# A change to a kernel

A Trainium2 kernel in raw Bass. Each change is traced through the code before it is run; then its result is given, and at the end why.

## The inputs

From the reference program:

~~~python
kernel_name = 'mk_decoder_preln_d2_seqx_r8_962f89'
~~~

The reference program's inputs, by name, type and shape:

~~~text
x: float32 [16, 64, 128]
ctx_1024: float32 [16, 64, 128]
mask_Bx1x1xS2_fk0: float32 [16, 1, 1, 64]
L0_attn_Wq: float32 [128, 128]
L0_attn_Wk: float32 [32, 128]
L0_attn_Wv: float32 [32, 128]
L0_attn_Wp: float32 [128, 128]
L0_attn_q_gain: float32 [16]
L0_xattn_Wq: float32 [128, 128]
L0_xattn_bq: float32 [128]
L0_xattn_Wk: float32 [128, 128]
L0_xattn_bk: float32 [128]
L0_xattn_Wv: float32 [128, 128]
L0_xattn_bv: float32 [128]
L0_xattn_Wo: float32 [128, 128]
L0_xattn_bo: float32 [128]
L0_ffn_gate_w: float32 [128, 8]
L0_ffn_w1: float32 [8, 128, 512]
L0_ffn_w2: float32 [8, 512, 128]
L0_ffn_w3: float32 [8, 128, 512]
L1_attn_Wqk_w: float32 [256, 128]
L1_attn_Wqk_b: float32 [256]
L1_attn_Wv_w: float32 [128, 128]
L1_attn_Wv_b: float32 [128]
L1_attn_Wn_w: float32 [16, 128]
L1_attn_Wn_b: float32 [16]
L1_attn_Wo_w: float32 [128, 128]
L1_attn_Wo_b: float32 [128]
L1_ffn_w1: float32 [128, 512]
L1_ffn_b1: float32 [512]
L1_ffn_w2: float32 [512, 128]
L1_ffn_b2: float32 [128]
~~~

## The kernel

This version passes the check below. Parts that the changes do not touch are left out, as marked.

~~~python
from contextlib import ExitStack
import numpy as np
import concourse.bass as bass
from concourse import mybir
F32 = mybir.dt.float32
BF16 = mybir.dt.bfloat16
I32 = mybir.dt.int32
ALU = mybir.AluOpType
ACT = mybir.ActivationFunctionType
X = mybir.AxisListType.X
P = 128
D = 128
BATCH, SEQ = 16, 64
NT = BATCH * SEQ // P
NQ = NT // 2
H, HD, NG, NR = 16, 8, 4, 4
# ... lines 17 to 19 left out
MAGIC = 1.5 * 2.0 ** 23
LN_EPS = 1e-5
RMS_EPS = float(np.finfo(np.float32).eps)
AUG = HD + 1
OW = H * AUG
# ... lines 25 to 27 left out
DEEP = 3
# ... lines 29 to 40 left out
JOBS = [(j[0], int(j[1])) for j in (
# ... lines 42 to 58 left out
OUT_BANK = {"A": "AC", "B": "AC", "D": "Op"}
def stages():
    st = {}
    def add(name, i, engine, cost, after, bank=None, emptied_by=()):
        st[name, i] = (engine, cost, [a for a in after if a and a[1] >= 0], bank, emptied_by)
    where = {j: n for n, j in enumerate(JOBS)}
    a_jobs, d_jobs = ([n for n, (L, _) in enumerate(JOBS) if L == k] for k in "AD")
    for n, (L, t) in enumerate(JOBS):
        def before(name, n=n):
            return name, n - DEEP
        A, masked = L == "A", L != "D"
        k = a_jobs.index(n) if A else 0
        x_from = {"A": None, "B": ("update", where["A", t]), "D": ("comb", t)}[L]
# ... lines 72 to 74 left out
        add("front", n, "vector", 1.68 if A else 0.38, [("rstd", n), before("xT"), k >= 4 and ("rotB", a_jobs[k - 4])])
        add("xT", n, "tensor", 0.1, [("front", n), before("proj"), before("projv")], "Mp", [("xTin", n)])
        add("xTin", n, "scalar", 0.32, [("xT", n), before("proj"), before("projv")])
        filled = n > 0 and ("turn" if JOBS[n - 1][0] == "A" else "proj", n - 1)
        if A:
            add("proj", n, "tensor", 0.1, [("xTin", n), k >= 4 and ("values", a_jobs[k - 4])], "Mp", [("qkvout", n)])
            add("qkvout", n, "scalar", 0.72, [("proj", n), k >= 2 and ("rotB", a_jobs[k - 2])])
            add("rotA", n, "vector", 0.57, [("qkvout", n)])
# ... lines 83 to 85 left out
        else:
            add("bias", n, "pool", 0.45, [("front", n), ("params", 0)])
            add("proj", n, "tensor", 0.45 if L == "B" else 0.9, [("xTin", n), filled], "Qp", [("take", n)])
        if L == "D":
            add("projv", n, "tensor", 0.22, [("proj", n), before("values")], "Mp", [("add", n)])
            add("add", n, "vector", 0.34, [("projv", n)])
            add("nexp", n, "scalar", 0.3, [("add", n), d_jobs.index(n) >= 4 and ("norm", d_jobs[d_jobs.index(n) - 4])])
        add("take", n, "scalar", {"A": 1.45, "B": 0.66, "D": 3.46}[L],
            [("turn" if A else "proj", n), before("scores"), before("again")])
        add("scores", n, "tensor", {"A": 1.34, "B": 0.8, "D": 1.05}[L],
            [("take", n), L == "B" and ("tkin", 2 * (t // 4)), L == "B" and ("tkin", 2 * (t // 4) + 1)], "Sp", [("shift", n)])
        add("shift", n, "vector", 1.33 if masked else 1.25, [("scores", n), before("values"), before("maxT")])
        if masked:
            add("maxT", n, "tensor", 0.22, [("shift", n)], "Mp", [("qadd", n)])
# ... lines 100 to 113 stand in the diff
        add("tk", i, "tensor", 1.6, [("textin", i // 2 * 2), ("textin", i // 2 * 2 + 1), ("params", 0)], f"FU{i % 2}", [("tkin", i)])
        add("tkin", i, "scalar", 2.84, [("tk", i)])
        add("tv", i, "tensor", 0.45, [("textin", i), ("params", 0)], "Mp", [("tvin", i)])
        add("tvin", i, "vector", 0.45, [("tv", i)])
    add("params", 0, "vector", 0.2, [("front", where["A", 1])])
    add("tnorm", 0, "pool", 1.75, [("tsum", 0)])
    add("tnorm2", 0, "vector", 0.45, [("tnorm", 0)])
    for i in range(NQ):
        add("text", i, "tensor", 0.25, [], "Mp", [("textin", i)])
        add("textin", i, "scalar", 0.42, [("text", i)])
        add("tn", i, "vector", 0.5, [("tnorm2", 0), ("tnT", i - 1)])
        add("tnT", i, "tensor", 0.22, [("tn", i)], "Mp", [("tnin", i)])
        add("tnin", i, "scalar", 0.42, [("tnT", i)])
    for q in range(NQ):
        add("pstats", q, "vector", 1.0, [("update", where["B", 2 * q + i]) for i in range(2)])
        add("prstd", q, "pool", 0.74, [("pstats", q)])
        add("pnorm", q, "vector", 0.65, [("prstd", q)])
        add("pT", q, "tensor", 0.22, [("pnorm", q)], "Qp", [("pTin", q)])
        add("pTin", q, "scalar", 0.42, [("pT", q), ("logits", q - 2)])
# ... lines 133 to 147 left out
    for u in range(UNITS):
        g = UNIT[u][0]
        add("W", u, "sp", 0.8, [("table", g), ("down", u - WB)])
        add("X", u, "sp", 0.8, [("table", g)] + [("scat", i) for i in range(2 * NT) if GROUP[i // 2] == g] + [("xgT", u - WB)])
        add("xgT", u, "tensor", 0.1, [("X", u)], "Mp", [("xgTin", u)])
# ... lines 153 to 188 left out
    for name, i in sorted(st):
# ... lines 190 to 192 left out
    for s in st:
        st[s][2][:] = [a for a in st[s][2] if a in st]
    return st, turn_of
def plan():
    st, turn_of = stages()
    followers, path = {}, {}
    for s, (_, _, after, _, _) in st.items():
        for a in after:
            followers.setdefault(a, []).append(s)
    missing = {s: len(followers.get(s, ())) for s in st}
    stack = [s for s in st if not missing[s]]
    while stack:
        s = stack.pop()
        path[s] = st[s][1] + LATENCY[st[s][0]] + LANDING.get(s[0], 0.0) + max((path[f] for f in followers.get(s, ())), default=0.0)
        for a in st[s][2]:
# ... lines 208 to 210 left out
    urgency = {s: path[s] + URGENCY.get(s[0], 0) for s in st}
# ... lines 212 to 214 left out
    missing = {s: len(st[s][2]) for s in st}
    for s in st:
        if not missing[s]:
            ready[st[s][0]].append(s)
    free_at = {"vector": 12.0, "scalar": 6.0, "tensor": 13.0, "pool": 9.0, "sp": 9.0}
    full, empties = {}, {}
    waiting = set(turn_of.values()) | set(turn_of)
    for s, (_, _, _, bank, emptied_by) in st.items():
# ... lines 223 to 229 stand in the diff
        for event in sorted(e for e in events if e[0] == now):
            events.remove(event)
            s = event[2]
            if not s:
                continue
            for filler in empties.get(s, ()):
                for bank in banks(filler):
                    full[bank] -= 1
            for f in followers.get(s, ()):
                missing[f] -= 1
                if not missing[f]:
                    ready[st[f][0]].append(f)
        for e in engines:
            can = [s for s in ready[e] if not any(full.get(k) for k in banks(s)) and turn_of.get(s) not in waiting] if free_at[e] <= now else []
            if can:
# ... lines 245 to 248 left out
                if st[s][3]:
                    for bank in banks(s):
                        full[bank] = len(st[s][4])
                free_at[e] = now + st[s][1]
                events += [(free_at[e], 1, ()), (free_at[e] + LATENCY[e] + LANDING.get(s[0], 0.0), 0, s)]
    assert sum(s in st for o in order.values() for s in o) == len(st)
    return order
def build(nc, d, out):
    ctx = ExitStack()
    with ctx:
        def sb(name, shape, dt=F32):
            return ctx.enter_context(nc.sbuf_tensor(name, shape, dt))
        def sem(name):
            return ctx.enter_context(nc.semaphore(name))
# ... lines 263 to 276 left out
        ident, emask = const(P), const(4)
# ... lines 278 to 284 left out
        params = sb("params", [P, d["params"].shape[1]])
        param = carve(params)
        w_out, b_out = {}, {}
        w_q, w_k, w_v, b_q, b_k, b_v = {}, {}, {}, {}, {}, {}
        for L, n in (("B", D), ("D", D + H)):
# ... lines 290 to 303 left out
        alphas = sb("alphas", [P, 4])
        inv_alphas = sb("inv_alphas", [P, 4])
        alpha20 = sb("alpha20", [P, 20])
        cgain, sgain = sb("cgain", [P, 20, HD]), sb("sgain", [P, 20, HD])
# ... lines 308 to 311 left out
        textv = sb("textv", [P, NT, H, AUG])
# ... lines 313 to 319 left out
        small = sb("small", [P, 4])
# ... lines 321 to 323 left out
        xnT = sb("xnT", [P, DEEP, P])
        xintT = sb("xintT", [P, DEEP, P], BF16)
        qkv = sb("qkv", [P, 2, 160])
        vn = sb("vn", [P, DEEP, D + H])
        sq = sb("sq", [P, 2, 20, HD])
# ... lines 329 to 331 left out
        qn, m1, m2 = (sb(n, [P, 20, HD]) for n in ("qn", "m1", "m2"))
        gav = sb("gav", [P, 4, 1])
        qkpad = sb("qkpad", [P, 2, 24, 16])
        mpad = sb("mpad", [P, 2, H, 16])
        vtok = sb("vtok", [P, 4, NG, AUG])
        qT = sb("qT", [P, DEEP, 2, P])
        keys = sb("keys", [P, DEEP, 2, 4, P])
        pT = sb("pT", [P, DEEP, H, 64])
        rden = sb("rden", [P, H])
# ... lines 341 to 347 stand in the diff
        xall = sb("xall", [P, NT, D])
        xallT = sb("xallT", [P, 2, 2, P])
        xg = sb("xg", [P, WB, D])
        xgT = sb("xgT", [P, 2, P])
        th = sb("th", [P, NB, 256])
# ... lines 353 to 372 left out
        mult = by_group("mult", lambda n, _: [P, 2, n], shared=False)
# ... lines 374 to 388 left out
        ha, hi_, hn, g0, g1, hd = (shared[:, 1024 * i:1024 * i + 1024].rearrange("p (k n) -> p k n", k=2) for i in range(6))
        fo = sb("fo", [P, 2 * D])
        hq = sb("hq", [P, FC, 256])
        b1x = sb("b1x", [P, FC])
        quarter = sb("quarter", [P, 1])
# ... lines 394 to 402 stand in the diff
        scattered = [sem(f"scattered{g}") for g in range(NGRP)]
        gathered = [sem(f"gathered{t}") for t in range(NT)]
        stored = sem("stored")
        before_ready, cleared = sem("before_ready"), sem("cleared")
        presets, step, pool_step = sem("presets_done"), sem("dve_step"), sem("pool_step")
        wabs_ready, alpha_mm, tern_ready = sem("wabs_ready"), sem("alpha_mm"), sem("tern_ready")
        tsum_ready, tnorm_ready, tn_ready = sem("tsum_ready"), sem("tnorm_ready"), sem("tn_ready")
        mask_loaded, tk_mm, tk_in, tv_mm, tv_in = (sem(n) for n in ("mask_loaded", "tk_mm", "tk_in", "tv_mm", "tv_in"))
# ... lines 411 to 417 stand in the diff
        Z = {n: sem("Z_" + n) for n in "b1_ready var_ready rstd_ready xn_ready xT_mm xT_in h_mm h_in node_ready f_ready gelu_ready mixed hq_ready out_mm fin".split()}
        kind = [L for L, _ in JOBS]
        tile = [t for _, t in JOBS]
        order = plan()
        def nth(n, kinds):
            return sum(k in kinds for k in kind[:n])
# ... lines 424 to 426 left out
        block = ctx.enter_context(nc.Block())
        @block.sync
        def _(sp):
            sp.dma_start(params_a[:, :], d["params_a"]).then_inc(dma_param_a, 16)
            sp.dma_start(text[:, :, :], d["ctx"].rearrange("(t p) n -> p t n", p=P)).then_inc(dma_text, 16)
            sp.dma_start(params[:, :], d["params"]).then_inc(dma_param, 16)
            sp.dma_start(mask_row[:, :], d["mask"]).then_inc(mask_loaded, 16)
            sp.wait_ge(presets, PRESETS)
            for g in range(NGRP):
                sp.dma_start(d["xg"][g].rearrange("(p c r) n -> p c (r n)", p=P, c=2 * max(SIZE)),
                             zeros[:, :].unsqueeze(1).to_broadcast([P, 2 * max(SIZE), 512])).then_inc(cleared, 16)
# ... lines 438 to 465 left out
        def _(pool):
# ... lines 467 to 474 left out
            nc.gpsimd.memset(qkpad[:, :, 16:24, AUG:AUG + 1], -1.0).then_inc(presets, 1)
# ... lines 476 to 487 left out
            def add_out_bias(n):
# ... lines 489 to 491 left out
                nc.gpsimd.tensor_tensor(x[:, t, :], x[:, t, :], b_out[kind[n]], ALU.add).then_inc(S["biased"], 1)
# ... lines 493 to 518 left out
            def rms_power(n):
                i = nth(n, "A")
                pool.wait_ge(S["rms_ready"], i + 1)
                power(rms[:, i % 2, 1, :], rms[:, i % 2, 0, :], minus_half).then_inc(S["rms_in"], 1)
# ... lines 523 to 543 left out
        def _(pe):
            mm, tr = nc.tensor.matmul, nc.tensor.transpose
            reader = {}
            def fill(bank, *readers):
                for r in reader.get(bank, ()):
                    pe.wait_ge(*r)
                reader[bank] = readers
# ... lines 551 to 554 left out
            mm(Mp[:, 0:4], ones[:, :], wabs[:, :], start=True, stop=True).then_inc(alpha_mm, 1)
# ... lines 556 to 576 left out
            def turn_rows(u):
                pe.wait_ge(xg_loaded[u % WB], 16 * (u // WB + 1))
                fill("Mp", (C["xgT_in"], u + 1))
                tr(Mp[:, 0:P], xg[:, u % WB, :], ident).then_inc(C["xgT_mm"], 1)
            def rank(g):
                fill("Mp", (C["rank_took"], g + 1))
# ... lines 583 to 585 left out
                mm(Mp[:, 0:n], before_b[:, :], hot_b[g][:, :], start=True, stop=False, skip_group_check=True)
                for s_ in range(1, SIZE[g]):
                    mm(Mp[:, s_ * E:n], ones_b[:, :], hot_b[g][:, 0:n - s_ * E], start=False, stop=s_ == SIZE[g] - 1,
                       skip_group_check=True)
                for t in range(SIZE[g]):
                    ins = mm(Mp[:, n:n + E], ones_b[:, :], hot_b[g][:, t * E:t * E + E], start=t == 0, stop=t == SIZE[g] - 1,
                             skip_group_check=True)
                ins.then_inc(C["rank_mm"], 1)
            def turn_x(n):
                fill("Mp", (S["xT_in"], n + 1))
                pe.wait_ge(S["xn_ready"], n + 1)
                if kind[n] == "A":
                    ins = tr(Mp[:, 0:P], xint[:, n % DEEP, :], ident)
                else:
                    ins = tr(Mp[:, 0:P], xn[:, n % DEEP, :], ident)
                ins.then_inc(S["xT_mm"], 1)
            def project(n):
                L, b = kind[n], n % DEEP
                pe.wait_ge(S["xT_in"], n + 1)
                if L == "A":
                    if n == 0:
                        pe.wait_ge(tern_ready, 3)
                    fill("Mp", (S["qkv_in"], nth(n, "A") + 1))
                    mm(Mp[:, 0:192], xintT[:, b, :], tern[:, 0:192], start=True, stop=True).then_inc(S["proj_mm"], 1)
                    return
                fill("Qp", (S["took"], n + 1))
                pe.wait_ge(dma_param, 16)
                for c in range(2):
                    ins = mm(Qp[:, c * P:c * P + P], w_q[L][:, c * P:c * P + P], xnT[:, b, :], start=True, stop=True)
                if L == "D":
                    for c in range(2):
                        ins = mm(Qp[:, 256 + c * P:256 + c * P + P], w_k[L][:, c * P:c * P + P], xnT[:, b, :],
                                 start=True, stop=True)
                ins.then_inc(S["proj_mm"], 1)
# ... lines 620 to 626 stand in the diff
                pe.wait_ge(text_in, 2 * half + 2)
                pe.wait_ge(dma_param, 16)
                pe.wait_ge(mask_loaded, 16)
                mm(FU[:, c, :], w_k["B"][:, c * P:c * P + P],
                   textT[:, 4 * half:4 * half + 4, :].rearrange("p t n -> p (t n)"), start=True, stop=False)
                mm(FU[:, c, :], mask_row[0:1, 0:P], mask_row[0:1, P + 512 * half:P + 512 * half + 512], start=False, stop=True)\
                    .then_inc(tk_mm, 1)
            def text_values(i):
                fill("Mp", (tv_in, i + 1))
                pe.wait_ge(text_in, i + 1)
                pe.wait_ge(dma_param, 16)
                for j in range(2):
                    ins = mm(Mp[:, j * P:j * P + P], textT[:, 2 * i + j, :], w_v["B"], start=True, stop=True)
                ins.then_inc(tv_mm, 1)
            def turn(n):
                b = n % DEEP
                fill("Qp", (S["took"], n + 1))
                pe.wait_ge(S["rotated"], nth(n, "A") + 1)
                for c in range(3):
                    ins = tr(Qp[:, c * P:c * P + P], qkpad[:, nth(n, "A") % 2, 8 * c:8 * c + 8, :].rearrange("p s c -> p (s c)"), ident)
                ins.then_inc(S["turn_mm"], 1)
            def key(n, c):
                if kind[n] == "B":
                    return keyT[:, c, :, tile[n] * P:tile[n] * P + P]
                return keys[:, n % DEEP, 0 if kind[n] == "A" else c, :, :]
            def by_query(n, first):
                b = n % DEEP
                for c in range(2):
                    for a in range(2):
                        o = slice(64 * a, 64 * a + 64)
                        for r in range(2):
                            rows = slice(64 * r, 64 * r + 64)
                            ins = mm(Sp2[o, r, 256 * c:256 * c + 256], qT[rows, b, c, o], key(n, c)[rows, :, o],
                                     start=first, stop=True, skip_group_check=not first)
                return ins
            def by_key(n, bank, first):
                b = n % DEEP
                for c in range(2):
                    for e in range(4):
                        for a in range(2):
                            o = slice(64 * a, 64 * a + 64)
                            for r in range(2):
                                rows = slice(64 * r, 64 * r + 64)
                                at = 64 * (4 * c + e)
                                ins = mm(bank[o, r, at:at + 64], key(n, c)[rows, e, o], qT[rows, b, c, o],
                                         start=first, stop=True, skip_group_check=not first)
                return ins
            def masked_out(bank, table):
                for c in range(2):
                    mm(bank[:, c, :], identb[:, :], table[:, :].unsqueeze(1).to_broadcast([P, 8, 64]), start=True, stop=False,
                       skip_group_check=True)
            Sp2 = Sp[:, :].rearrange("p (c n) -> p c n", c=2)
            def scores(n):
                L = kind[n]
                fill("Sp", (S["shifted"], n + 1))
# ... lines 682 to 684 left out
                if L == "B":
# ... lines 686 to 688 left out
            def turn_max(n):
                i = nth(n, "AB")
                fill("Mp", (S["q_shifted"], i + 1))
                pe.wait_ge(S["shifted"], n + 1)
                for c in range(2):
                    ins = tr(Mp[:, c * P:c * P + P], mpad[:, i % 2, 8 * c:8 * c + 8, :].rearrange("p s c -> p (s c)"), ident)
                ins.then_inc(S["maxT_mm"], 1)
            def scores_again(n):
                i = nth(n, "AB")
                for c in range(2):
                    fill(f"FU{c}", (S["exps_ready"], i + 1))
                if kind[n] == "A":
                    masked_out(FU, causalT_b)
                pe.wait_ge(S["q_shifted"], i + 1)
                by_key(n, FU, kind[n] != "A").then_inc(S["again_mm"], 1)
# ... lines 704 to 709 stand in the diff
                else:
                    pe.wait_ge(S["exps_ready"], nth(n, "AB") + 1)
                if L == "A":
                    pe.wait_ge(S["qkv_in"], nth(n, "A") + 1)
# ... lines 714 to 727 stand in the diff
                fill(name, (S["yT_in"], n + 1))
                if kind[n] == "A":
                    pe.wait_ge(S["quantised"], nth(n, "A") + 1)
                    ins = tr(bank[:, 0:P], yint[:, b, :], ident)
                else:
                    pe.wait_ge(S["normed"], n + 1)
                    ins = tr(bank[:, 0:P], y[:, b, :, :].rearrange("p h c -> p (h c)"), ident)
                ins.then_inc(S["yT_mm"], 1)
            def project_out(n):
                b = n % DEEP
                bank, name = out_bank(n)
                fill(name, (S["x_updated"], n + 1))
                pe.wait_ge(S["yT_in"], n + 1)
                if kind[n] == "A":
                    ins = mm(bank[:, 0:D], yintT[:, b, :], tern[:, 192:320], start=True, stop=True)
                else:
                    ins = mm(bank[:, 0:D], yT[:, b, :], w_out[kind[n]], start=True, stop=True)
                ins.then_inc(S["out_mm"], 1)
            def turn_two(bank, name, src, signal, *readers):
                fill(name, *readers)
                for i in range(2):
                    ins = tr(bank[:, i * P:i * P + P], src[:, i, :], ident)
# ... lines 750 to 759 left out
            def logits(q):
                fill("Mp", (C["lg_in"], q + 1))
                pe.wait_ge(C["xT_in"], q + 1)
                for i in range(2):
                    ins = mm(Mp[:, E * i:E * i + E], xallT[:, q % 2, i, :], gate_w, start=True, stop=True)
# ... lines 765 to 768 left out
            def similarity(p):
                fill("Mp", (G["pick_ready"], p + 1))
                pe.wait_ge(G["xT_in"], p + 1)
                pe.wait_ge(tn_in, NQ)
                for i in range(2):
                    for half in range(2):
                        c = slice(64 * half, 64 * half + 64)
                        ins = mm(Mp[c, 64 * i:64 * i + 64], xzT[:, i, c], tnormT[:, 2 * p + i, c], start=True, stop=True)
# ... lines 777 to 780 left out
            def get_rows(p):
                fill("Op", (G["x_updated"], p + 1))
                pe.wait_ge(G["pickT_in"], p + 1)
                for i in range(2):
                    ins = mm(Op[:, P * i:P * i + P], pickT[:, i, :], text[:, 2 * p + i, :], start=True, stop=True)
# ... lines 786 to 789 left out
            def hidden(k):
                def piece(p):
                    bank, name = ((Qp, "Qp"), (Mp, "Mp"))[k]
                    fill(name, (Z["h_in"], 2 * p + k + 1))
                    pe.wait_ge(Z["xT_in"], p + 1)
                    for i in range(2):
                        c = 2 * k + i
                        ins = mm(bank[:, 256 * i:256 * i + 256], f_w1[:, c * P:c * P + P],
# ... lines 798 to 800 left out
            def last_out(p):
                fill("Mp", (Z["fin"], p + 1))
                pe.wait_ge(Z["hq_ready"], 2 * p + 2)
                for i in range(2):
                    for c in range(FC):
                        ins = mm(Mp[:, P * i:P * i + P], hq[:, c, P * i:P * i + P], f_w2[:, c, :],
# ... lines 807 to 813 stand in the diff
            for stage, i in order["tensor"]:
                pieces[stage](i)
        @block.scalar
        def _(act):
            act.dma_start(x[:, :, :], d["x"].rearrange("(t p) n -> p t n", p=P)).then_inc(dma_x, 16)
            act.dma_start(consts[:, :], d["consts"]).then_inc(dma_const, 16)
            def copy(o, i):
                return nc.scalar.activation(o, i, ACT.Copy)
            def copy_two(o, bank):
                return copy(o.rearrange("p t n -> p (t n)"), bank[:, 0:256])
            def unit_out(u):
# ... lines 825 to 827 left out
                nc.scalar.activation(th[:, u % NB, :], FU[:, u % 2, 0:256], ACT.Tanh, scale=0.5)
                copy(uu[:, u % NB, :], FU[:, u % 2, 256:512]).then_inc(C["u_in"], 1)
            def x_turned(n):
                b = n % DEEP
                act.wait_ge(S["xT_mm"], n + 1)
                if n >= DEEP:
                    act.wait_ge(S["proj_mm"], n - DEEP + 1)
                    act.wait_ge(S["projv_mm"], nth(n - DEEP + 1, "D"))
                if kind[n] == "A":
                    nc.scalar.activation(xintT[:, b, :], Mp[:, 0:P], ACT.Copy, bias=-MAGIC).then_inc(S["xT_in"], 1)
                else:
                    copy(xnT[:, b, :], Mp[:, 0:P]).then_inc(S["xT_in"], 1)
            def qkv_out(n):
                i = nth(n, "A")
                act.wait_ge(S["proj_mm"], n + 1)
                if i >= 2:
                    act.wait_ge(S["rotated"], i - 1)
                if i >= 4:
                    act.wait_ge(S["pv_mm"], [m for m in range(n) if kind[m] == "A"][i - 4] + 1)
                nc.scalar.activation(sq[:, i % 2, :, :].rearrange("p s c -> p (s c)"), Mp[:, 0:160], ACT.Square)
                copy(qkv[:, i % 2, :], Mp[:, 0:160])
                nc.scalar.activation(vtok[:, i % 4, :, 0:HD], Mp[:, 160:192].rearrange("p (g c) -> p g c", c=HD), ACT.Copy,
                                     scale=gav[:, i % 4, :]).then_inc(S["qkv_in"], 1)
            def decay(n):
                i = nth(n, "D")
                act.wait_ge(S["added"], i + 1)
                if i >= 4:
                    act.wait_ge(S["normed"], [m for m in range(n) if kind[m] == "D"][i - 4] + 1)
                nc.scalar.activation(nexp[:, i % 4, :], vn[:, n % DEEP, D:D + H], ACT.Exp, scale=-1.0).then_inc(S["n_in"], 1)
            def take(n):
                L, b = kind[n], n % DEEP
                if L == "A":
                    act.wait_ge(S["turn_mm"], nth(n, "A") + 1)
                else:
                    act.wait_ge(S["proj_mm"], n + 1)
                if n >= DEEP:
                    act.wait_ge(S["scores_mm"], n - DEEP + 1)
                    act.wait_ge(S["again_mm"], nth(n - DEEP + 1, "AB"))
                if L == "A":
                    copy(qT[:, b, :, :].rearrange("p c n -> p (c n)"), Qp[:, 0:256])
                    for e in range(4):
                        ins = nc.scalar.activation(keys[:, b, 0, e, :], Qp[:, 256:384], ACT.Copy, scale=emask[:, e:e + 1])
                    ins.then_inc(S["took"], 1)
                    return
                for c in range(2):
                    ins = nc.scalar.activation(qT[:, b, c, :], Qp[:, c * P:c * P + P], ACT.Identity, bias=b_q[L][:, c:c + 1])
                if L == "D":
                    for c in range(2):
                        for e in range(4):
                            ins = nc.scalar.activation(keys[:, b, c, e, :], Qp[:, 256 + c * P:256 + c * P + P], ACT.Identity,
                                                       bias=b_k[L][:, c, e:e + 1], scale=emask[:, e:e + 1])
                ins.then_inc(S["took"], 1)
            def text_keys_in(i):
                half, c = divmod(i, 2)
                act.wait_ge(tk_mm, i + 1)
                for e in range(4):
                    ins = nc.scalar.activation(keyT[:, c, e, 512 * half:512 * half + 512], FU[:, c, :], ACT.Identity,
                                               bias=b_k["B"][:, c, e:e + 1], scale=emask[:, e:e + 1])
                ins.then_inc(tk_in, 1)
            def exps(n):
                i = nth(n, "AB")
                act.wait_ge(S["again_mm"], i + 1)
                if n >= DEEP:
                    act.wait_ge(S["pv_mm"], n - DEEP + 1)
                nc.scalar.activation(pT[:, n % DEEP, :, :].rearrange("p h q -> p (h q)"), FU[:, :, :].rearrange("p c n -> p (c n)"),
                                     ACT.Exp, scale=SCALE).then_inc(S["exps_ready"], 1)
            def y_turned(n):
                b = n % DEEP
# ... lines 896 to 905 stand in the diff
            def tnorm_turned(i):
                act.wait_ge(tn_mm, i + 1)
                copy_two(tnormT[:, 2 * i:2 * i + 2, :], Mp).then_inc(tn_in, 1)
            def quarter_turned(q):
                act.wait_ge(C["xT_mm"], q + 1)
# ... lines 911 to 917 left out
            def rows_turned(u):
# ... lines 919 to 921 left out
                copy(xgT[:, u % 2, :], Mp[:, 0:P]).then_inc(C["xgT_in"], 1)
            def save_rows(u):
# ... lines 924 to 926 left out
                copy(ys[:, u % WB, :], AC[:, 0:P]).then_inc(C["y_saved"], 1)
# ... lines 928 to 961 left out
            pieces = dict(xTin=x_turned, qkvout=qkv_out, take=take, exps=exps, nexp=decay, tkin=text_keys_in,
                          yTin=y_turned,
# ... lines 964 to 969 left out
        def _(dve):
            v = nc.vector
            count = [0]
            def link(ins):
                count[0] += 1
                ins.then_inc(step, 1)
                dve.wait_ge(step, count[0])
# ... lines 977 to 987 left out
            def quantise(src, g, inv, o):
                link(v.tensor_reduce(small[:, 0:1], src, X, ALU.max, apply_absolute_value=True))
                link(v.tensor_scalar(g, small[:, 0:1], 1e-8, 1.0 / 127.0, ALU.max, ALU.mult))
                link(v.reciprocal(inv, g))
                return v.tensor_scalar(o, src, inv, MAGIC, ALU.mult, ALU.add)
# ... lines 993 to 997 left out
            v.tensor_reduce(wabs[:, 3:4], w_p, X, ALU.add, apply_absolute_value=True).then_inc(wabs_ready, 1)
            def job_stats(n):
                L, t = kind[n], tile[n]
                if L == "B":
                    dve.wait_ge(S["x_updated"], job("A", t) + 1)
                if L == "D":
                    dve.wait_ge(C["x_updated"], t + 1)
# ... lines 1005 to 1014 left out
            v.tensor_copy(identb[:, :], ident).then_inc(tern_ready, 1)
# ... lines 1016 to 1031 left out
            for i, (a, b) in enumerate(parts + ((192, 320),)):
                src = w_qkv[:, a:b] if i < 3 else w_p
# ... lines 1034 to 1036 left out
            v.tensor_scalar(tern[:, :], tq[:, :], MAGIC, None, ALU.subtract).then_inc(tern_ready, 1)
# ... lines 1038 to 1052 left out
            def rotate_a(n):
                i = nth(n, "A")
                b = i % 2
                dve.wait_ge(S["qkv_in"], i + 1)
                if i:
                    dve.wait_ge(S["rms_ready"], i)
                if i >= 2:
                    dve.wait_ge(S["rms_in"], i - 1)
                link(v.tensor_reduce(rr[:, :], sq[:, b, :, :], X, ALU.add))
                v.scalar_tensor_tensor(rms[:, b, 0, :], rr[:, :], 1.0 / HD, e_of[:, i % 4, :], ALU.mult, ALU.add)\
                    .then_inc(S["rms_ready"], 1)
            def rotate_b(n):
                i = nth(n, "A")
                b = i % 2
                dve.wait_ge(S["rms_in"], i + 1)
                if i:
                    dve.wait_ge(S["rotated"], i)
# ... lines 1070 to 1078 left out
                v.tensor_tensor(qkpad[:, b, 16:24, 0:HD].rearrange("p (u g) c -> p u g c", u=2),
                                m1[:, 16:20, :].unsqueeze(1).to_broadcast([P, 2, NG, HD]),
                                m2[:, 16:20, :].unsqueeze(1).to_broadcast([P, 2, NG, HD]), ALU.add).then_inc(S["rotated"], 1)
            def add_bias(n):
                dve.wait_ge(S["projv_mm"], nth(n, "D") + 1)
                if n >= DEEP:
                    dve.wait_ge(S["pv_mm"], n - DEEP + 1)
                    if kind[n - DEEP] == "D":
                        dve.wait_ge(S["n_in"], nth(n - DEEP + 1, "D"))
                v.tensor_tensor(vn[:, n % DEEP, :], Mp[:, 0:D + H], b_v["D"], ALU.add).then_inc(S["added"], 1)
            def text_values_in(i):
                dve.wait_ge(tv_mm, i + 1)
                v.tensor_tensor(textv[:, 2 * i:2 * i + 2, :, 0:HD], Mp[:, 0:256].rearrange("p (t h c) -> p t h c", t=2, c=HD),
                                b_v["B"].rearrange("p (h c) -> p h c", c=HD).unsqueeze(1).to_broadcast([P, 2, H, HD]), ALU.add)\
                    .then_inc(tv_in, 1)
            def shift(n):
                dve.wait_ge(S["scores_mm"], n + 1)
                sc = Sp[:, :].rearrange("p (h k) -> p h k", h=H)
                if kind[n] == "D":
                    if n >= DEEP:
                        dve.wait_ge(S["pv_mm"], n - DEEP + 1)
                    v.tensor_tensor(pT[:, n % DEEP, :, :], sc, causalT.unsqueeze(1).to_broadcast([P, H, 64]), ALU.mult)\
                        .then_inc(S["shifted"], 1)
                    return
                i = nth(n, "AB")
                if i >= 2:
                    dve.wait_ge(S["maxT_mm"], i - 1)
                for r in range(2):
                    at = mpad[:, i % 2, :, AUG].rearrange("p (c r e) -> p c r e", c=2, r=2)
                    ins = v.tensor_reduce(at[:, :, r, :], sc[:, 8 * r:8 * r + 8, :].rearrange("p (c e) k -> p c e k", c=2), X, ALU.max)
                ins.then_inc(S["shifted"], 1)
            def shift_queries(n):
                i = nth(n, "AB")
                dve.wait_ge(S["maxT_mm"], i + 1)
                dve.wait_ge(S["took"], n + 1)
                q = qT[:, n % DEEP, :, :].rearrange("p c n -> p (c n)")
                v.tensor_tensor(q, q, Mp[:, 0:256], ALU.add).then_inc(S["q_shifted"], 1)
            def norm(n):
                L, b = kind[n], n % DEEP
# ... lines 1118 to 1147 stand in the diff
                    dve.wait_ge(S["biased"], nth(n, "BD") + 1)
                    v.tensor_tensor(x[:, t, :], x[:, t, :], (AC if OUT_BANK[L] == "AC" else Op)[:, 0:D], ALU.add)\
                        .then_inc(S["x_updated"], 1)
            def two(t0):
                return x[:, t0:t0 + 2, :].rearrange("p t n -> p (t n)")
            def both(g, a):
                return a.unsqueeze(1).to_broadcast([P, 2, SIZE[g], E])
            def top(g, k):
                link(v.tensor_reduce(thr[g][:, k, :], base[g][:, k, :, :], X, ALU.max))
                link(v.tensor_tensor(tied[g][:, :, :], base[g][:, k, :, :], thr[g][:, k, :].unsqueeze(2).to_broadcast([P, SIZE[g], E]),
                                     ALU.is_equal))
                link(v.scalar_tensor_tensor(tied[g][:, :, :], tied[g][:, :, :], -64.0, iota8.unsqueeze(1).to_broadcast([P, SIZE[g], E]),
                                            ALU.mult, ALU.add))
                link(v.tensor_reduce(first[g][:, :], tied[g][:, :, :], X, ALU.min))
                link(v.tensor_tensor(hot[g][:, k, :, :], tied[g][:, :, :], first[g][:, :].unsqueeze(2).to_broadcast([P, SIZE[g], E]),
# ... lines 1163 to 1173 left out
            def slots(g):
                dve.wait_ge(C["rank_mm"], g + 1)
                link(v.tensor_tensor(place[g][:, :, :], Mp[:, 0:SIZE[g] * E].rearrange("p (t e) -> p t e", e=E),
                                     ebase.unsqueeze(1).to_broadcast([P, SIZE[g], E]), ALU.add))
# ... lines 1178 to 1180 left out
                link(v.tensor_reduce(slot_f[g][:, :, :], chosen[g][:, :, :, :], X, ALU.add))
                v.tensor_copy(slot[g][:, :, :], slot_f[g][:, :, :]).then_inc(C["slot_ready"], 1)
            def table(g):
                link(v.tensor_scalar(tiles_of[:, :], tiles_of[:, :], MAGIC, MAGIC, ALU.add, ALU.subtract))
                counts = tiles_of[:, :].unsqueeze(1)
                link(v.tensor_tensor(tri[:, :, :], counts.to_broadcast([P, E, E]), ltri, ALU.mult))
# ... lines 1187 to 1223 left out
            def combine(t):
# ... lines 1225 to 1229 left out
                v.scalar_tensor_tensor(x[:, t, :], yr[:, t, 1, :], mult[g][:, 1, t - FIRST[g]:t - FIRST[g] + 1], x[:, t, :],
                                       ALU.mult, ALU.add).then_inc(C["x_updated"], 1)
# ... lines 1232 to 1252 left out
            def nodes(p, k):
# ... lines 1254 to 1259 left out
                v.tensor_scalar(n_, n_, MAGIC, MAGIC, ALU.add, ALU.subtract).then_inc(Z["node_ready"], 1)
                dve.wait_ge(Z["node_ready"], 2 * p + k + 1)
                v.scalar_tensor_tensor(hi, hi, 1.0 / 64, n_, ALU.mult, ALU.subtract).then_inc(Z["f_ready"], 1)
            def blend(p, k):
                a, b, h = g0[:, k, :], g1[:, k, :], hd[:, k, :]
                if p:
                    dve.wait_ge(Z["out_mm"], p)
# ... lines 1267 to 1278 left out
            def finish(p):
                dve.wait_ge(Z["out_mm"], p + 1)
# ... lines 1281 to 1287 left out
            def text_inverse(_):
# ... lines 1289 to 1291 left out
            def with_params(_):
# ... lines 1293 to 1300 left out
            def experts_stats(q):
                dve.wait_ge(S["x_updated"], max(job("B", 2 * q), job("B", 2 * q + 1)) + 1)
# ... lines 1303 to 1313 left out
            def match_stats(p):
                dve.wait_ge(S["x_updated"], max(job("D", 2 * p), job("D", 2 * p + 1)) + 1)
# ... lines 1316 to 1318 left out
            def match_norm(p):
                tt = slice(2 * p, 2 * p + 2)
# ... lines 1321 to 1323 left out
                link(v.reciprocal(xnorm[:, tt], xnorm[:, tt]))
# ... lines 1325 to 1332 left out
            def add_rows(p):
                dve.wait_ge(G["got_mm"], p + 1)
                v.tensor_tensor(two(2 * p), two(2 * p), Op[:, 0:256], ALU.add).then_inc(G["x_updated"], 1)
                dve.wait_ge(G["x_updated"], p + 1)
                moments([2 * p, 2 * p + 1]).then_inc(Z["var_ready"], 1)
            def last_norm(p):
                dve.wait_ge(Z["rstd_ready"], p + 1)
                dve.wait_ge(G["xT_mm"], p + 1)
                for i in range(2):
                    ins = normalise(xz[:, i, :], 2 * p + i)
# ... lines 1343 to 1349 stand in the diff
                          nodes1=lambda p: nodes(p, 1), blend0=lambda p: blend(p, 0), blend1=lambda p: blend(p, 1),
                          finish=finish)
            for stage, i in order["vector"]:
                pieces[stage](i)
def layout(a):
    f = np.float32
    order = np.array([4 * (h % 4) + h // 4 for h in range(H)])
    place = np.array([8 * r + 4 * c + e for c in range(2) for r in range(2) for e in range(4)])
    def heads(m, axis, order=order):
        shape = m.shape[:axis] + (H, HD) + m.shape[axis + 1:]
        return np.take(m.reshape(shape), order, axis).reshape(m.shape)
    def slots(m, fill=0.0):
        o = np.zeros((m.shape[0], H, 16), f)
        o[:, :, 0:HD] = m.reshape(m.shape[0], H, HD)[:, place]
        return o.reshape(m.shape[0], H * 16)
# ... lines 1365 to 1371 left out
    inv = f(1.0) / np.power(f(10000.0), np.arange(0, HD, 2, dtype=f) / f(HD)).astype(f)
    ang = (at.astype(f)[:, None] * inv[None, :]).astype(f)
    c, s = np.cos(ang).astype(f), np.sin(ang).astype(f)
    rope_c = np.broadcast_to(np.concatenate([c, c], 1)[:, None], (P, 20, HD))
    rope_s = np.broadcast_to(np.concatenate([s, -s], 1)[:, None], (P, 20, HD))
# ... lines 1377 to 1385 left out
    def column(b, ones=None):
        o = slots(b.reshape(1, -1)).reshape(H, 16)
# ... lines 1388 to 1390 left out
    def split(c):
        return np.stack([np.where(emask[:, e:e + 1] > 0, c, f(0)) for e in range(4)], 2)
    params = [slots(a[n + "Wq"]), slots(a[n + "Wk"]), a[n + "Wv"], a[n + "Wo"]]
# ... lines 1394 to 1425 left out
~~~

## The check

Each version is built for the chip and then run in the instruction-level simulator with its race detector on. The run must end, and the outputs must be finite and agree with the reference within bounds. A version can fail by a data race, a semaphore race, a deadlock, NaN or inf, wrong values, a read of memory that it has not written, or a refusal by the build. The simulator fills memory that was never written with NaN and refuses most reads of bytes that still belong to an earlier tile. The race detector takes semaphore waits and drains, with what follows from them, as order. Queue order serves between TensorE's matmuls and transposes, except in the row-tile case below; on another engine it does not order a compute instruction's write after an earlier compute instruction's read, whatever the distance. It also counts as data races, when nothing orders them, two engines on one PSUM bank and 32-partition quadrant, reads included; two matmuls from different row tiles of one tiling mode into one bank and quadrant; and two Pool instructions in which different Q7 cores both read or both write the same 16 partitions, the cores being counted from each operand's start partition. A wait on an engine's compute instruction covers its earlier compute instructions. Most reads of SBUF or PSUM bytes last written under another tensor's name are refused, padding included.

## Change 1, to the kernel above

~~~diff
--- before.py
+++ after.py
@@ -100,14 +100,16 @@
             add("qadd", n, "vector", 0.45, [("maxT", n)])
             add("again", n, "tensor", 1.56 if A else 1.05, [("qadd", n)], "FU", [("exps", n)])
             add("exps", n, "scalar", 1.07, [("again", n), before("values")])
-        add("values", n, "tensor", 1.92, [("exps" if masked else "shift", n), L == "D" and ("add", n), A and ("qkvout", n),
-                                          L == "B" and ("tvin", t // 2), before("yT")], "Op", [("norm", n)])
+        add("values", n, "tensor", 1.1, [("exps" if masked else "shift", n), L == "D" and ("add", n), A and ("qkvout", n),
+                                          L == "B" and ("tvin", t // 2), before("yT")], "OA", [("norm", n)])
         add("norm", n, "vector", 0.33 if L == "D" else 0.62, [("values", n), before("yT"), L == "D" and ("nexp", n)])
         if A:
-            add("yq", n, "vector", 1.06, [("norm", n)])
+            add("ymax", n, "vector", 0.3, [("norm", n)])
+            add("swap", n, "tensor", 0.15, [("ymax", n)], "Mp", [("yq", n)])
+            add("yq", n, "vector", 0.95, [("swap", n)])
         ob = OUT_BANK[L]
         add("yT", n, "tensor", 0.1, [("yq" if A else "norm", n), before("out")], ob, [("yTin", n)])
-        add("yTin", n, "scalar", 0.32, [("yT", n), before("out")])
+        add("yTin", n, "scalar", 0.6, [("yT", n), before("out")])
         add("out", n, "tensor", 0.1 if A else 0.22, [("yTin", n)], ob, [("update", n)])
         add("update", n, "vector", 0.58 if A else 0.33, [("out", n), ("bias", n)])
     for i in range(4):
@@ -223,7 +225,7 @@
         for r in emptied_by:
             empties.setdefault(r, []).append(s)
     def banks(s):
-        return ("FU0", "FU1") if st[s][3] == "FU" else (st[s][3],)
+        return {"FU": ("FU0", "FU1"), "OA": ("Op", "AC")}.get(st[s][3], (st[s][3],))
     events = [(t, 1, ()) for t in free_at.values()]
     while events:
         now = min(e[0] for e in events)
@@ -341,7 +343,8 @@
         nexp = sb("nexp", [P, 4, H])
         y = sb("y", [P, DEEP, H, HD])
         yint = sb("yint", [P, DEEP, D])
-        ygam = sb("ygam", [P, DEEP, 1])
+        ygam = sb("ygam", [P, DEEP, 2])
+        ymax, ybig = sb("ymax", [P, DEEP, 2]), sb("ybig", [P, 2])
         yT = sb("yT", [P, DEEP, P])
         yintT = sb("yintT", [P, DEEP, P], BF16)
         qt = sb("qt", [P, D])
@@ -394,9 +397,9 @@
         Sp = ctx.enter_context(nc.psum_tensor("Sp", [P, 1024], F32))
         FU = ctx.enter_context(nc.psum_tensor("FU", [P, 2, 512], F32))
         Qp = ctx.enter_context(nc.psum_tensor("Qp", [P, 512], F32))
-        Op = ctx.enter_context(nc.psum_tensor("Op", [P, 512], F32))
+        OA = ctx.enter_context(nc.psum_tensor("OA", [P, 2, 512], F32))
+        Op, AC = OA[:, 0, :], OA[:, 1, :]
         Mp = ctx.enter_context(nc.psum_tensor("Mp", [P, 512], F32))
-        AC = ctx.enter_context(nc.psum_tensor("AC", [P, 512], F32))
         dma_x, dma_text, dma_const, dma_param_a, dma_param = (sem(n) for n in (
             "x_loaded", "text_loaded", "consts_loaded", "params_a_loaded", "params_loaded"))
         w_loaded, xg_loaded, y_stored = ([sem(f"{n}{i}") for i in range(WB)] for n in ("w_loaded", "xg_loaded", "y_stored"))
@@ -411,7 +414,7 @@
         text_mm, text_in, tn_mm, tn_in = sem("text_mm"), sem("text_in"), sem("tn_mm"), sem("tn_in")
         S = {n: sem("S_" + n) for n in (
             "var_ready rstd_ready xn_ready xT_mm xT_in proj_mm projv_mm turn_mm took scores_mm shifted maxT_mm q_shifted again_mm "
-            "exps_ready pv_mm normed quantised yT_mm yT_in out_mm x_updated biased qkv_in rms_ready rms_in rotated added n_in").split()}
+            "exps_ready pv_mm normed quantised yT_mm yT_in out_mm x_updated ymax_ready swap_mm swap_in biased qkv_in rms_ready rms_in rotated added n_in").split()}
         C = {n: sem("C_" + n) for n in "var_ready rstd_ready xn_ready xT_mm xT_in logits_mm lg_in hot_ready rank_mm rank_took slot_ready "
              "tab_ready home_ready z_ready zexp_ready mult_ready xgT_mm xgT_in gu_mm u_in gated h_ready down_mm y_saved x_updated".split()}
         G = {n: sem("G_" + n) for n in "var_ready powers_ready xn_ready xT_mm xT_in sim_mm pick_ready pickT_mm pickT_in got_mm x_updated".split()}
@@ -620,7 +623,11 @@
             def project_values(n):
                 fill("Mp", (S["added"], nth(n, "D") + 1))
                 pe.wait_ge(S["xT_in"], n + 1)
-                mm(Mp[:, 0:D + H], xnT[:, n % DEEP, :], w_v["D"], start=True, stop=True).then_inc(S["projv_mm"], 1)
+                mm(Mp[:, 0:D + 8], xnT[:, n % DEEP, :], w_v["D"][:, 0:D + 8], start=True, stop=True)
+                for a in range(2):
+                    ins = mm(Mp[64 * a:64 * a + 64, D + 8:D + H], xnT[:, n % DEEP, 64 - 64 * a:128 - 64 * a], w_v["D"][:, D + 8:D + H],
+                             start=True, stop=True)
+                ins.then_inc(S["projv_mm"], 1)
             def text_keys(i):
                 half, c = divmod(i, 2)
                 fill(f"FU{c}", (tk_in, i + 1))
@@ -704,6 +711,7 @@
             def values(n):
                 L, b, t = kind[n], n % DEEP, tile[n]
                 fill("Op", (S["normed"], n + 1))
+                fill("AC", (S["normed"], n + 1))
                 if L == "D":
                     pe.wait_ge(S["shifted"], n + 1)
                     pe.wait_ge(S["added"], nth(n, "D") + 1)
@@ -714,14 +722,24 @@
                 if L == "B":
                     pe.wait_ge(tv_in, t // 2 + 1)
                 w = HD if L == "D" else AUG
-                for h in range(H):
-                    for a in range(2):
-                        c = slice(64 * a, 64 * a + 64)
-                        v = {"A": vtok[c, nth(n, "A") % 4, h % NG, :], "B": textv[c, t, h, :], "D": vn[c, b, HD * h:HD * h + HD]}[L]
-                        ins = mm(Op[c, w * h:w * h + w], pT[c, b, h, :], v, start=True, stop=True)
+                for i in range(H // 2):
+                    for r in range(2):
+                        h = 8 * r + i
+                        for a in range(2):
+                            c = slice(64 * a, 64 * a + 64)
+                            o = slice(64 * (a ^ r), 64 * (a ^ r) + 64)
+                            v = {"A": vtok[c, nth(n, "A") % 4, h % NG, :], "B": textv[c, t, h, :], "D": vn[c, b, HD * h:HD * h + HD]}[L]
+                            ins = mm(OA[o, r, w * i:w * i + w], pT[c, b, h, :], v, start=True, stop=True)
                 ins.then_inc(S["pv_mm"], 1)
             def out_bank(n):
                 return (AC, "AC") if OUT_BANK[kind[n]] == "AC" else (Op, "Op")
+            def swap_max(n):
+                i, b = nth(n, "A"), n % DEEP
+                fill("Mp", (S["swap_in"], i + 1))
+                pe.wait_ge(S["ymax_ready"], i + 1)
+                for a in range(2):
+                    ins = mm(Mp[64 * a:64 * a + 64, 0:2], ident[:, 64 - 64 * a:128 - 64 * a], ymax[:, b, :], start=True, stop=True)
+                ins.then_inc(S["swap_mm"], 1)
             def turn_y(n):
                 b = n % DEEP
                 bank, name = out_bank(n)
@@ -807,7 +825,7 @@
                                  start=(c == 0), stop=(c == FC - 1))
                 ins.then_inc(Z["out_mm"], 1)
             pieces = dict(xT=turn_x, proj=project, turn=turn, scores=scores, maxT=turn_max,
-                          again=scores_again, projv=project_values, tk=text_keys, tv=text_values, values=values, yT=turn_y, out=project_out,
+                          again=scores_again, projv=project_values, tk=text_keys, tv=text_values, values=values, swap=swap_max, yT=turn_y, out=project_out,
                           text=turn_text, tnT=turn_tnorm, pT=turn_quarter, logits=logits, xgT=turn_rows, rank=rank,
                           gu=gate_up, down=down, gT=turn_match, sim=similarity, pickT=turn_pick,
                           got=get_rows, zT=turn_last, zh0=hidden(0), zh1=hidden(1), zout=last_out)
@@ -896,10 +914,12 @@
                 act.wait_ge(S["yT_mm"], n + 1)
                 if n >= DEEP:
                     act.wait_ge(S["out_mm"], n - DEEP + 1)
-                if kind[n] == "A":
-                    nc.scalar.activation(yintT[:, b, :], AC[:, 0:P], ACT.Copy, bias=-MAGIC).then_inc(S["yT_in"], 1)
-                else:
-                    copy(yT[:, b, :], (AC if OUT_BANK[kind[n]] == "AC" else Op)[:, 0:P]).then_inc(S["yT_in"], 1)
+                o, src = (yintT if kind[n] == "A" else yT)[:, b, :], AC if OUT_BANK[kind[n]] == "AC" else Op
+                bias = -MAGIC if kind[n] == "A" else 0.0
+                nc.scalar.activation(o[0:64, :], src[0:64, 0:P], ACT.Copy, bias=bias)
+                nc.scalar.activation(o[64:128, :].rearrange("p (a n) -> p a n", a=2),
+                                     src[64:128, 0:P].rearrange("p (a n) -> p a n", a=2)[:, ::-1, :], ACT.Copy, bias=bias)\
+                    .then_inc(S["yT_in"], 1)
             def text_turned(i):
                 act.wait_ge(text_mm, i + 1)
                 copy_two(textT[:, 2 * i:2 * i + 2, :], Mp).then_inc(text_in, 1)
@@ -1118,30 +1138,45 @@
                 dve.wait_ge(S["pv_mm"], n + 1)
                 if n >= DEEP:
                     dve.wait_ge(S["yT_mm"], n - DEEP + 1)
+                w = HD if L == "D" else AUG
+                o = OA[:, :, 0:8 * w].rearrange("p r (h c) -> p r h c", c=w)
+                out = y[:, b, :, :].rearrange("p (r h) c -> p r h c", r=2)
                 if L == "D":
                     j = nth(n, "D")
                     dve.wait_ge(S["n_in"], j + 1)
-                    v.tensor_tensor(y[:, b, :, :], Op[:, 0:D].rearrange("p (h c) -> p h c", c=HD),
-                                    nexp[:, j % 4, :].unsqueeze(2).to_broadcast([P, H, HD]), ALU.mult).then_inc(S["normed"], 1)
+                    v.tensor_tensor(out, o, nexp[:, j % 4, :].rearrange("p (r h) -> p r h", r=2).unsqueeze(3).to_broadcast([P, 2, 8, HD]),
+                                    ALU.mult).then_inc(S["normed"], 1)
                     return
-                o = Op[:, 0:OW].rearrange("p (h c) -> p h c", c=AUG)
                 if n:
                     dve.wait_ge(S["normed"], n)
-                link(v.reciprocal(rden[:, :], o[:, :, HD]))
-                v.tensor_tensor(y[:, b, :, :], o[:, :, 0:HD], rden[:, :].unsqueeze(2).to_broadcast([P, H, HD]), ALU.mult)\
-                    .then_inc(S["normed"], 1)
+                link(v.reciprocal(rden[:, :].rearrange("p (r h) -> p r h", r=2), o[:, :, :, HD]))
+                v.tensor_tensor(out, o[:, :, :, 0:HD], rden[:, :].rearrange("p (r h) -> p r h", r=2).unsqueeze(3).to_broadcast([P, 2, 8, HD]),
+                                ALU.mult).then_inc(S["normed"], 1)
+            def largest_y(n):
+                i, b = nth(n, "A"), n % DEEP
+                dve.wait_ge(S["normed"], n + 1)
+                v.tensor_reduce(ymax[:, b, :], y[:, b, :, :].rearrange("p (r h) c -> p r (h c)", r=2), X, ALU.max,
+                                apply_absolute_value=True).then_inc(S["ymax_ready"], 1)
             def quantise_y(n):
                 i, b = nth(n, "A"), n % DEEP
-                dve.wait_ge(S["normed"], n + 1)
+                dve.wait_ge(S["swap_mm"], i + 1)
+                dve.wait_ge(S["ymax_ready"], i + 1)
                 if i:
                     dve.wait_ge(S["quantised"], i)
-                quantise(y[:, b, :, :].rearrange("p h c -> p (h c)"), ygam[:, b, :], small[:, 1:2], yint[:, b, :])\
-                    .then_inc(S["quantised"], 1)
+                v.tensor_tensor(ybig[:, :], ymax[:, b, :], Mp[:, 0:2][:, ::-1], ALU.max).then_inc(S["swap_in"], 1)
+                dve.wait_ge(S["swap_in"], i + 1)
+                link(v.tensor_scalar(ygam[:, b, :], ybig[:, :], 1e-8, 1.0 / 127.0, ALU.max, ALU.mult))
+                link(v.reciprocal(ybig[:, :], ygam[:, b, :]))
+                src = y[:, b, :, :].rearrange("p h c -> p (h c)")
+                for r in range(2):
+                    c = slice(64 * r, 64 * r + 64)
+                    ins = v.tensor_scalar(yint[:, b, c], src[:, c], ybig[:, r:r + 1], MAGIC, ALU.mult, ALU.add)
+                ins.then_inc(S["quantised"], 1)
             def update(n):
                 L, t, b = kind[n], tile[n], n % DEEP
                 dve.wait_ge(S["out_mm"], n + 1)
                 if L == "A":
-                    link(v.tensor_tensor(small[:, 3:4], ygam[:, b, :], alphas[:, 3:4], ALU.mult))
+                    link(v.tensor_tensor(small[:, 3:4], ygam[:, b, 0:1], alphas[:, 3:4], ALU.mult))
                     v.scalar_tensor_tensor(x[:, t, :], AC[:, 0:D], small[:, 3:4], x[:, t, :], ALU.mult, ALU.add)\
                         .then_inc(S["x_updated"], 1)
                 else:
@@ -1343,7 +1378,7 @@
                 ins.then_inc(Z["xn_ready"], 1)
             pieces = dict(stats=job_stats, front=front, rotA=rotate_a, rotB=rotate_b, add=add_bias, shift=shift, qadd=shift_queries,
                           tvin=text_values_in,
-                          norm=norm, update=update, tnorm2=text_inverse, params=with_params,
+                          norm=norm, ymax=largest_y, update=update, tnorm2=text_inverse, params=with_params,
                           tn=text_normalised, pstats=experts_stats, pnorm=experts_norm, lgcopy=logits_out, route=route, slots=slots, table=table, yq=quantise_y,
                           spread=spread, mults=mults, gate=gate, comb=combine, gstats=match_stats, gnorm=match_norm,
                           best=best_row, gadd=add_rows, znorm=last_norm, nodes0=lambda p: nodes(p, 0),
~~~

### Trace

1. The hunks, in order.
- Planner: "values" takes bank "OA"; A jobs gain "ymax" and "swap" (Mp, emptied by "yq").
- `banks`: "OA" stands for Op and AC.
- `ygam` becomes [P, DEEP, 2]; new `ymax`, `ybig`.
- PSUM: `Op` and `AC` become views of one tensor `OA` [P, 2, 512]; still 8 banks.
- New semaphores `ymax_ready`, `swap_mm`, `swap_in`.
- `project_values`: the last 8 columns are made with token halves swapped.
- `values`: `fill("AC", ...)` added; output `OA[o, r, ...]` with `o` from `a ^ r`.
- New `swap_max` on TensorE into `Mp[:, 0:2]`.
- `y_turned`: two activations, the second with `::-1`.
- `norm` reads both banks; new `largest_y`; `quantise_y` rewritten; `update` takes `ygam[:, b, 0:1]`.
- Both `pieces` tables extended.

2. `values`, i = 0. The operands `pT[c, ...]` and `v` start at partition 64a, so `a` selects the row tile; the output start selects the column tile.
- r=0, a=0: rows 0-63 into Op, partitions 0-63.
- r=0, a=1: rows 64-127 into Op, partitions 64-127.
- r=1, a=0: rows 0-63 into AC, partitions 64-127.
- r=1, a=1: rows 64-127 into AC, partitions 0-63.

Do two row tiles meet in one bank and quadrant? Each (bank, half) pair receives one row tile for every i, so inside the stage none do. The widest column is 9·7+9 = 72, inside a bank. Every matmul has `start=True, stop=True`; by the Trainium skill, "PSUM — Partial Sum Buffer", such a start clears written-bits and leaves data, so earlier heads survive.

3. Neighbours of `values` on TensorE. Consecutive `values` stages use the same map. The other writers of Op and AC (`turn_y`, `project_out`, `get_rows`) use 128 rows, another tiling mode, and each goes through `fill`, which waits for the previous reader; that reader waited on the previous filler's completion. `fill("AC", (S["normed"], n + 1))` makes the next AC filler wait for `norm`. For an A job: values(n) → normed n+1 → `turn_y` fills AC with reader `yT_in` → `project_out` with reader `x_updated` → next values waits on that. The filler of AC in `down` is left out.

4. Two readers of OA at once? `norm` (VectorE) reads Op and AC; `y_turned` (ScalarE) reads AC, or Op for a D job, and `save_rows` (ScalarE) reads AC. `norm(n)` waits `pv_mm` n+1, and values(n) waited through both `fill` calls for the last registered reader of each bank. The next filler waits `normed`, so its ScalarE reader follows `norm`. `yT_in` rides on the second activation, which covers the first. The `norm` operand spans two banks through a later dimension of one tensor with row 1024, so it stays inside the partition's row.

5. Planner and deadlock. "values" waits until Op and AC both have `full` 0, then sets both to 1; "norm" lowers both through `banks(filler)`. The new emptier "yq" is a Vector stage whose inputs are already placed: "yq" follows "swap", "swap" follows "ymax". The waits in the new code match planner edges: `ymax_ready` i+1 (swap after ymax), `swap_mm` i+1 (yq after swap), `swap_in` i+1 (next Mp filler after yq). Likely no cycle forms. The ordering lines for counted semaphores (153-192) are left out; line 189 loops over `sorted(st)`, and the printed counts `i + 1` need A jobs in order for the two new stages, which also follows from "norm" running in order on the same queue.

6. Layout. After `values`, partition p holds heads 0-7 of token p and heads 8-15 of token p^64. `rden` is read from column HD of the same banks, so it is in the same layout. For D: `project_values` puts columns 128-135 (heads 0-7) at the token's own partition. For a=0, `xnT[:, b, 64:128]` lands on partitions 0-63 in columns 136-143, so partition p holds token p+64's gates for heads 8-15. a=1 uses `0:64` onto 64-127. `add_bias` reads `Mp[:, 0:144]`, all written. `nexp` as "p (r h)" then matches `o`. This needs `b_v["D"]` equal across partitions; its layout is left out, but it was added to token rows before, so it is a per-column bias. All three matmuls use 128 rows.

7. `swap_max`. With `ident[:, 64:128]` as lhsT, out[m] = ymax[64+m], so `Mp[p, j] = ymax[p^64, j]`. `ymax[p, 0]` is token p's maximum over the first half of the features, `ymax[p, 1]` token p^64's over the second half.
- `ybig[p, 0] = max(ymax[p, 0], ymax[p^64, 1])`: token p's full maximum.
- `ybig[p, 1] = max(ymax[p, 1], ymax[p^64, 0])`: token p^64's full maximum.

`yint` columns 0-63 use `ybig[:, 0:1]`, 64-127 use `ybig[:, 1:2]`, each the owning token's inverse scale. `update` works on unswapped tokens and takes `ygam[:, b, 0:1]`, token p's. The instruction has one PSUM input only.

8. `y_turned`. After the transpose, partition f is a feature and column p a partition of `y`. Features 64-127 at column p belong to token p^64, so reversing the two 64-column blocks restores token order; features 0-63 are copied straight. The negative step is on a middle dimension (step −64, start 64). The Trainium skill, "SBUF — State Buffer", records a backwards later step measured on VectorE; for ScalarE from PSUM it does not say, nor for the one-element reversal of `Mp[:, 0:2]`. `bias=0.0` is a float immediate, the same form as `-MAGIC`.

9. Same-engine hazards on VectorE.
- `y` read by `largest_y` after `normed` n+1: ordered.
- `ymax[:, b]` rewritten at job n+3: `norm(n+3)` waits `yT_mm` n+1; `turn_y(n)` waited `quantised`, which follows `swap_mm` and the `ybig` read. Both old readers are covered; slot 0 at jobs 0, 3, 6, if all are A jobs, shows the chain.
- `ybig` written at job i after `quantised` ≥ i, which covers both `tensor_scalar` reads of job i−1.
- `ybig` → `ygam`: the `swap_in` wait. Reciprocal overwrites `ybig` after the `link`, and its own `link` precedes the two reads.
- `ygam[:, b]` rewritten at n+3 against `update(n)`: `norm(n+3)` waits `normed` n+3 and `pv_mm` n+4. values(n+3) follows yT(n) by `before("yT")`; the latest AC filler is then yT(n) (reader `yT_in`) or later. Could values(n+3) slip in between yT(n) and out(n)? If so, `update(n)` comes after `norm(n+3)` and could trail `quantise_y(n+3)`. `shift(n+3)` and the printed edges do not forbid it, but it needs ymax, swap and yq of n+3 to pass out(n), which is ready once `norm(n+3)` frees AC. With `update(n)` placed first, its `ygam` read carries `link`, which orders it before any later write. The ordering lines are left out.

10. Mp. `swap_max` fills Mp with reader `swap_in` i+1, raised by the only Mp read. The ScalarE readers of later fills come after that wait. Removed: `quantise(...)` for y, whose `normed` wait is replaced by `ymax_ready`; `small[:, 0:2]` loses a user, and `quantise_y` no longer touches it.

11. Weighing. No fault is certain on the printed lines. Possible ones, in rank: a refusal of a reversed operand, then a changed plan that exposes an unprinted wait, as in step 9. The riskiest new access is the row-tiled write into AC beside ScalarE's reads of it, closed by `fill("AC", (S["normed"], n + 1))` and the `a ^ r` map. The version is expected to pass.

Verdict before the run: it passes the check (chance of passing: 66 in 100).

### Result

The version passed the check. It also gave the right result on a Trainium2 chip.

## Why change 1 passed

A near version failed with a data race:

~~~text
RaceCondition: Single-core race (core 0)
READ(ymax) without proper synchronization with prior op WRITE(ymax) which is DVE instruction #171, but this READ is only synchronized with DVE instructions through #170.
Prior Instruction I-6421 : DVE TensorReduce wait:S[S_swap_mm]>=3 out=[dt.float32@ymax_set:[[2, 128], [1, 2]]] in=[dt.float32@y_set:[[384, 128], [64, 2], [1, 64]]] op=AluOpType.max axis=AxisListType.X apply_absolute_value=True  update:S[S_ymax_ready]++1
[cut]
~~~

From that version to this one:

~~~diff
--- before.py
+++ after.py
@@ -345,5 +345,5 @@
         yint = sb("yint", [P, DEEP, D])
         ygam = sb("ygam", [P, DEEP, 2])
-        ymax, ybig = sb("ymax", [P, 2]), sb("ybig", [P, 2])
+        ymax, ybig = sb("ymax", [P, DEEP, 2]), sb("ybig", [P, 2])
         yT = sb("yT", [P, DEEP, P])
         yintT = sb("yintT", [P, DEEP, P], BF16)
@@ -735,9 +735,9 @@
                 return (AC, "AC") if OUT_BANK[kind[n]] == "AC" else (Op, "Op")
             def swap_max(n):
-                i = nth(n, "A")
+                i, b = nth(n, "A"), n % DEEP
                 fill("Mp", (S["swap_in"], i + 1))
                 pe.wait_ge(S["ymax_ready"], i + 1)
                 for a in range(2):
-                    ins = mm(Mp[64 * a:64 * a + 64, 0:2], ident[:, 64 - 64 * a:128 - 64 * a], ymax[:, :], start=True, stop=True)
+                    ins = mm(Mp[64 * a:64 * a + 64, 0:2], ident[:, 64 - 64 * a:128 - 64 * a], ymax[:, b, :], start=True, stop=True)
                 ins.then_inc(S["swap_mm"], 1)
             def turn_y(n):
@@ -1156,7 +1156,5 @@
                 i, b = nth(n, "A"), n % DEEP
                 dve.wait_ge(S["normed"], n + 1)
-                if i:
-                    dve.wait_ge(S["swap_mm"], i)
-                v.tensor_reduce(ymax[:, :], y[:, b, :, :].rearrange("p (r h) c -> p r (h c)", r=2), X, ALU.max,
+                v.tensor_reduce(ymax[:, b, :], y[:, b, :, :].rearrange("p (r h) c -> p r (h c)", r=2), X, ALU.max,
                                 apply_absolute_value=True).then_inc(S["ymax_ready"], 1)
             def quantise_y(n):
@@ -1166,5 +1164,5 @@
                 if i:
                     dve.wait_ge(S["quantised"], i)
-                v.tensor_tensor(ybig[:, :], ymax[:, :], Mp[:, 0:2][:, ::-1], ALU.max).then_inc(S["swap_in"], 1)
+                v.tensor_tensor(ybig[:, :], ymax[:, b, :], Mp[:, 0:2][:, ::-1], ALU.max).then_inc(S["swap_in"], 1)
                 dve.wait_ge(S["swap_in"], i + 1)
                 link(v.tensor_scalar(ygam[:, b, :], ybig[:, :], 1e-8, 1.0 / 127.0, ALU.max, ALU.mult))
~~~

The weak place is the reuse of `ymax`, which has two readers: `swap_max` on TensorE and the `ybig` maximum in `quantise_y`.

The near version kept one `ymax[:, :]` and guarded the rewrite only with `dve.wait_ge(S["swap_mm"], i)`, which covers the TensorE reader alone. The message names the write, I-6421, with `S_swap_mm>=3`, so i = 3. The reader is cut. It is likely the `ybig` read for i = 2, placed after I-6421 on the Vector queue: both readers for i = 3 are behind `ymax_ready` 4, and the swap for i = 2 had finished. On `ymax_ready`, that read waits only for 3. No printed planner edge holds the next "ymax" behind the previous "yq". With that reader, the message gives the rule: a read needs a wait or an explicit drain that covers the last write, even on the same engine. On a chip (not run) the read would likely take the next job's maxima.

In the passing version the read has the same waits; `ymax[:, b, :]` with `b = n % DEEP` protects it. A slot returns at n+3 at the earliest. There `norm` waits for `yT_mm` n+1, and `turn_y(n)` waited for `quantised`, which follows both readers.

The trace in hindsight. The second item of step 9 decided it: the chain `yT_mm` n+1, `quantised`, `swap_mm` covers both old readers of a `ymax` slot. One reason in step 5 does not hold: "norm" running in order on the Vector queue does not order two ready "ymax" stages, and "swap" is on TensorE; their order rests on left-out lines. Step 11 ranked the AC write riskiest; the near run failed on `ymax`.

Left-out lines or a guess carried step 3 (`down`), step 5 (stage order), step 6 (`b_v["D"]`) and step 9's "jobs 0, 3, 6". The chip result settles both reversed operands of step 8. The `ygam` doubt of step 9 remains in the passing code: no printed wait holds `quantise_y(n+3)` behind `update(n)`. The pass shows only that this plan does not hit it; other plans are not run.

To carry over. When a change adds a small buffer between stages that a planner interleaves across jobs, list every reader, including those on the writer's own engine. Then check that the next job's write goes to another slot, whose next write is ordered after every reader, or that the planner holds the write behind the last reader and the write is ordered after it.
